# Reordering around the attention start, x2 split and dt scan, and a column-halved last batch of the down projection with its layer-norm statistics

A Trainium2 kernel in raw Bass, reviewed for correctness before it was run.

## The reference

~~~python
import numpy as np
import jax
import jax.numpy as jnp
def _softmax(x, axis=-1):
    return jax.nn.softmax(x, axis=axis)
def _gelu(x):
    return jax.nn.gelu(x, approximate=True)
def _silu(x):
    return jax.nn.silu(x)
def _sigmoid(x):
    return jax.nn.sigmoid(x)
def _layernorm(x, axis=-1, eps=1e-05):
    m = jnp.mean(x, axis=axis, keepdims=True)
    v = jnp.var(x, axis=axis, keepdims=True)
    return (x - m) / jnp.sqrt(v + eps)
def _scatter_add(tgt, idx, src, axis=0):
    return tgt.at[idx].add(src)
def _segment_sum(src, seg, n):
    return jax.ops.segment_sum(src, seg, n)
kernel_name = 'mk_decoder_postln_d1_seqx_r8_7bde76'
def setup_inputs(seed: int=0):
    np.random.seed(seed)
    _w = jnp.asarray
    def _rec_inputs():
        import jax
        import jax.numpy as jnp
        _rk = jax.random.key(seed)
        x = -0.0003929 + 0.9999 * jax.random.normal(jax.random.fold_in(_rk, 1), (8, 128, 512), jnp.float32)
        _lenS = 128 - jax.random.randint(jax.random.fold_in(_rk, 7), (8,), 0, max(1, 128 // 4) + 1, jnp.int32)
        _lenS2 = 128 - jax.random.randint(jax.random.fold_in(_rk, 8), (8,), 0, max(1, 128 // 4) + 1, jnp.int32)
        _ctx_1024P = jax.random.normal(jax.random.fold_in(_rk, 11), (8, 16, 128), jnp.float32)
        _ctx_1024c = jax.random.dirichlet(jax.random.fold_in(_rk, 511), 0.3 * jnp.ones((16,), jnp.float32), (8, 128))
        _ctx_1024t = jnp.einsum('bsk,bkd->bsd', _ctx_1024c, _ctx_1024P)
        _ctx_1024t = _ctx_1024t * jax.lax.rsqrt(jnp.mean(jnp.square(_ctx_1024t)) + 1e-12) * 0.953939
        ctx_1024 = -1.39393e-06 + 0.999914 * (_ctx_1024t + 0.3 * jax.random.normal(jax.random.fold_in(_rk, 611), (8, 128, 128), jnp.float32))
        _validS = jnp.arange(128)[None, :] < _lenS[:, None]
        _validS2 = jnp.arange(128)[None, :] < _lenS2[:, None]
        _causal = jnp.tril(jnp.ones((128, 128), dtype=bool))
        mask_SxS2_ff0 = jnp.where(jnp.ones((128, 128), dtype=bool), 0.0, -1000000000.0).astype(jnp.float32)
        return (x, ctx_1024, mask_SxS2_ff0)
    x, ctx_1024, mask_SxS2_ff0 = _rec_inputs()
    def _L0_attn_setup():
        import jax, jax.numpy as jnp
        import numpy as np
        B, S, HID = (2, 256, 512)
        H, P, N, G, K = (128, 64, 128, 8, 4)
        INTER = H * P
        CONV_DIM = INTER + 2 * G * N
        CHUNK = 128
        EPS = 1e-05
        DT_MIN, DT_MAX = (0.0, 100.0)
        def _segsum(a):
            c = a.shape[-1]
            s = jnp.cumsum(a, axis=-1)
            diff = s[..., :, None] - s[..., None, :]
            mask = jnp.tril(jnp.ones((c, c), dtype=bool))
            return jnp.where(mask, diff, -jnp.inf)
        key = jax.random.key(seed)
        ks = jax.random.split(key, 4)
        proj = INTER + CONV_DIM + H
        return {'x': jax.random.normal(ks[0], (B, S, HID), jnp.float32), 'in_proj_w': jax.random.normal(ks[1], (proj, HID), jnp.float32) * 0.02, 'conv_w': jax.random.normal(ks[2], (CONV_DIM, 1, K), jnp.float32) * 0.2, 'conv_b': jnp.zeros((CONV_DIM,), jnp.float32), 'dt_bias': jnp.ones((H,), jnp.float32), 'A_log': jnp.log(jnp.arange(1, H + 1, dtype=jnp.float32)), 'D': jnp.ones((H,), jnp.float32), 'norm_w': jnp.ones((INTER,), jnp.float32), 'out_proj_w': jax.random.normal(ks[3], (HID, INTER), jnp.float32) * 0.02}
    _L0_attn_all = _L0_attn_setup()
    _L0_attn_in = {k: v for k, v in _L0_attn_all.items() if k in ('in_proj_w', 'conv_w', 'conv_b', 'dt_bias', 'A_log', 'D', 'norm_w', 'out_proj_w')}
    del _L0_attn_all
    def _L0_xattn_setup():
        import math
        import jax, jax.numpy as jnp
        import numpy as np
        N_HEADS = 32
        N_KV_HEADS = 8
        N_REP = N_HEADS // N_KV_HEADS
        HEAD_DIM = 512 // N_HEADS
        key = jax.random.key(seed)
        kq, kk, kv = jax.random.split(key, 3)
        B, S, T = (2, 256, 256)
        q = jax.random.normal(kq, (B, S, N_HEADS * HEAD_DIM), dtype=jnp.float32)
        k = jax.random.normal(kk, (B, T, N_KV_HEADS * HEAD_DIM), dtype=jnp.float32)
        v = jax.random.normal(kv, (B, T, N_KV_HEADS * HEAD_DIM), dtype=jnp.float32)
        mask = jnp.zeros((S, T), dtype=jnp.float32)
        return {'q': q, 'k': k, 'v': v, 'start_pos': 0, 'mask': mask}
    _L0_xattn_all = _L0_xattn_setup()
    _L0_xattn_in = {k: v for k, v in _L0_xattn_all.items() if k in ()}
    del _L0_xattn_all
    def _L0_ffn_setup():
        import jax, jax.numpy as jnp
        import numpy as np
        HD, M = (512, 1792)
        key = jax.random.key(seed)
        k_x, k_g, k_u, k_d = jax.random.split(key, 4)
        scale = 1.0 / np.sqrt(HD)
        x = jax.random.normal(k_x, (4, 256, HD), dtype=jnp.float16)
        W_gate = jax.random.normal(k_g, (M, HD), dtype=jnp.float16) * jnp.float16(scale)
        W_up = jax.random.normal(k_u, (M, HD), dtype=jnp.float16) * jnp.float16(scale)
        W_down = jax.random.normal(k_d, (HD, M), dtype=jnp.float16) * jnp.float16(1.0 / np.sqrt(M))
        return {'x': x, 'W_gate': W_gate, 'W_up': W_up, 'W_down': W_down}
    _L0_ffn_all = _L0_ffn_setup()
    _L0_ffn_in = {k: v for k, v in _L0_ffn_all.items() if k in ('W_gate', 'W_up', 'W_down')}
    del _L0_ffn_all
    return {'x': x, 'ctx_1024': ctx_1024, 'mask_SxS2_ff0': mask_SxS2_ff0, 'L0_attn_in_proj_w': _L0_attn_in['in_proj_w'], 'L0_attn_conv_w': _L0_attn_in['conv_w'], 'L0_attn_conv_b': _L0_attn_in['conv_b'], 'L0_attn_dt_bias': _L0_attn_in['dt_bias'], 'L0_attn_A_log': _L0_attn_in['A_log'], 'L0_attn_D': _L0_attn_in['D'], 'L0_attn_norm_w': _L0_attn_in['norm_w'], 'L0_attn_out_proj_w': _L0_attn_in['out_proj_w'], 'L0_ffn_W_gate': _L0_ffn_in['W_gate'], 'L0_ffn_W_up': _L0_ffn_in['W_up'], 'L0_ffn_W_down': _L0_ffn_in['W_down']}
def reference(x, ctx_1024, mask_SxS2_ff0, L0_attn_in_proj_w, L0_attn_conv_w, L0_attn_conv_b, L0_attn_dt_bias, L0_attn_A_log, L0_attn_D, L0_attn_norm_w, L0_attn_out_proj_w, L0_ffn_W_gate, L0_ffn_W_up, L0_ffn_W_down):
    import jax
    import jax.numpy as jnp
    def _L0_attn_ref(x, in_proj_w, conv_w, conv_b, dt_bias, A_log, D, norm_w, out_proj_w):
        import jax, jax.numpy as jnp
        import numpy as np
        B, S, HID = (2, 256, 512)
        H, P, N, G, K = (128, 64, 128, 8, 4)
        INTER = H * P
        CONV_DIM = INTER + 2 * G * N
        CHUNK = 128
        EPS = 1e-05
        DT_MIN, DT_MAX = (0.0, 100.0)
        def _segsum(a):
            c = a.shape[-1]
            s = jnp.cumsum(a, axis=-1)
            diff = s[..., :, None] - s[..., None, :]
            mask = jnp.tril(jnp.ones((c, c), dtype=bool))
            return jnp.where(mask, diff, -jnp.inf)
        b, s, _ = x.shape
        proj = jnp.einsum('bsd,ed->bse', x, in_proj_w)
        gate = proj[..., :INTER]
        hBC = proj[..., INTER:INTER + CONV_DIM]
        dt = proj[..., INTER + CONV_DIM:]
        xc = jnp.transpose(hBC, (0, 2, 1))
        xc = jax.lax.conv_general_dilated(xc, conv_w, (1,), [(K - 1, 0)], dimension_numbers=('NCH', 'OIH', 'NCH'), feature_group_count=CONV_DIM)
        xc = xc + conv_b[None, :, None]
        hBC = jax.nn.silu(jnp.transpose(xc, (0, 2, 1)))
        hs = hBC[..., :INTER].reshape(b, s, H, P)
        Bm = hBC[..., INTER:INTER + G * N].reshape(b, s, G, N)
        Cm = hBC[..., INTER + G * N:].reshape(b, s, G, N)
        A = -jnp.exp(A_log)
        dt = jnp.clip(jax.nn.softplus(dt + dt_bias), DT_MIN, DT_MAX)
        rep = H // G
        Bh = jnp.repeat(Bm, rep, axis=2)
        Ch = jnp.repeat(Cm, rep, axis=2)
        nc = s // CHUNK
        xch = (hs * dt[..., None]).reshape(b, nc, CHUNK, H, P)
        Bc = Bh.reshape(b, nc, CHUNK, H, N)
        Cc = Ch.reshape(b, nc, CHUNK, H, N)
        A_dt = (dt * A).reshape(b, nc, CHUNK, H).transpose(0, 3, 1, 2)
        A_cum = jnp.cumsum(A_dt, axis=-1)
        L = jnp.exp(_segsum(A_dt))
        Y_diag = jnp.einsum('bzlhn,bzshn,bhzls,bzshp->bzlhp', Cc, Bc, L, xch)
        decay_states = jnp.exp(A_cum[..., -1:] - A_cum)
        states = jnp.einsum('bzlhn,bhzl,bzlhp->bzhpn', Bc, decay_states, xch)
        states_p = jnp.concatenate([jnp.zeros_like(states[:, :1]), states], axis=1)
        A_last = jnp.pad(A_cum[..., -1], ((0, 0), (0, 0), (1, 0)))
        decay_chunk = jnp.exp(_segsum(A_last))
        new_states = jnp.einsum('bhzc,bchpn->bzhpn', decay_chunk, states_p)
        prev = new_states[:, :-1]
        Y_off = jnp.einsum('bzlhn,bzhpn,bhzl->bzlhp', Cc, prev, jnp.exp(A_cum))
        Y = (Y_diag + Y_off).reshape(b, s, H, P) + hs * D[None, None, :, None]
        y = Y.reshape(b, s, INTER)
        g = y * jax.nn.silu(gate)
        gg = g.reshape(b, s, G, INTER // G)
        var = jnp.mean(gg * gg, axis=-1, keepdims=True)
        gg = gg * jax.lax.rsqrt(var + EPS)
        out = gg.reshape(b, s, INTER) * norm_w
        return jnp.einsum('bsi,oi->bso', out, out_proj_w)
    def _L0_xattn_ref(q, k, v, start_pos, mask):
        import math
        import jax, jax.numpy as jnp
        import numpy as np
        N_HEADS = 32
        N_KV_HEADS = 8
        N_REP = N_HEADS // N_KV_HEADS
        HEAD_DIM = 512 // N_HEADS
        b, s, _ = q.shape
        t = k.shape[1]
        xq = q.reshape(b, s, N_KV_HEADS, N_REP, HEAD_DIM)
        xk = k.reshape(b, t, N_KV_HEADS, HEAD_DIM)
        xv = v.reshape(b, t, N_KV_HEADS, HEAD_DIM)
        scores = jnp.einsum('bsgrd,btgd->bgrst', xq, xk) / math.sqrt(HEAD_DIM)
        scores = scores + mask
        probs = jax.nn.softmax(scores.astype(jnp.float32), axis=-1).astype(q.dtype)
        out = jnp.einsum('bgrst,btgd->bsgrd', probs, xv)
        return out.reshape(b, s, N_HEADS * HEAD_DIM)
    def _L0_ffn_ref(x, W_gate, W_up, W_down):
        import jax, jax.numpy as jnp
        import numpy as np
        HD, M = (512, 1792)
        gate = jnp.einsum('bsh,mh->bsm', x, W_gate)
        up = jnp.einsum('bsh,mh->bsm', x, W_up)
        h = jax.nn.silu(gate) * up
        out = jnp.einsum('bsm,hm->bsh', h, W_down)
        return out
    x = _layernorm(x + _L0_attn_ref(x, L0_attn_in_proj_w, L0_attn_conv_w, L0_attn_conv_b, L0_attn_dt_bias, L0_attn_A_log, L0_attn_D, L0_attn_norm_w, L0_attn_out_proj_w), axis=-1)
    x = _layernorm(x + _L0_xattn_ref(x, ctx_1024, ctx_1024, 0, mask_SxS2_ff0), axis=-1)
    x = _layernorm(x + _L0_ffn_ref(x, L0_ffn_W_gate, L0_ffn_W_up, L0_ffn_W_down), axis=-1)
    return x
_drawn_inputs = setup_inputs
def setup_inputs(seed=0):
    import zlib
    import numpy as np
    out = dict(_drawn_inputs(seed))
    spreads = {'mask_SxS2_ff0': (0.0, 0.783),
     'L0_attn_conv_b': (0.0, 0.1),
     'L0_attn_dt_bias': (1.0, 0.6),
     'L0_attn_D': (1.0, 0.2),
     'L0_attn_norm_w': (1.0, 0.2)}
    factors = {'L0_attn_A_log': 8.0}
    for name, (base, spread) in spreads.items():
        noise = np.random.default_rng([zlib.crc32(name.encode()), seed]).standard_normal(out[name].shape)
        drawn = base * np.exp(spread * noise) if base else spread * noise
        out[name] = jnp.asarray(drawn.astype(out[name].dtype))
    for name, factor in factors.items():
        out[name] = (out[name] * factor).astype(out[name].dtype)
    return out
~~~

## The kernel before

This version passed the check below.

Parts that the change does not touch are left out, as marked.

~~~python
from contextlib import ExitStack
import numpy as np
import concourse.bass as bass
from concourse import mybir
F32 = mybir.dt.float32
F32R = mybir.dt.float32r
F16 = mybir.dt.float16
BF16 = mybir.dt.bfloat16
ALU = mybir.AluOpType
ACT = mybir.ActivationFunctionType
AX = mybir.AxisListType
P = 128
BATCH = 8
SEQ = 128
HID = 512
TOK = BATCH * SEQ
KD = HID // P
HALF = 512
HB = HALF // SEQ
HEADS = 128
HD = 64
GROUPS = 8
TILES = HEADS * HD // P
TPG = TILES // GROUPS
TPH = 4
TAPS = 4
EPS = 1e-5
NEVER = -3.0e38
WARM = 14
GATE0, HS0, B0, C0, DT0 = 0, TILES, 2 * TILES, 2 * TILES + GROUPS, 2 * TILES + 2 * GROUPS
PER = TPG + 1
STEPS = GROUPS * PER
# ... lines 33 to 38 left out
KV = 8
REP = 4
AD = 16
FF = 1792
MT = FF // P
CHUNKS = BATCH * KD
VW = 32
X2_STEPS = (25, 27, 29, 31)
FAR = 3.0e38
def build(nc, x_nat, x_t, w_in, conv_w, conv_b, dt_bias, a_log, d_skip, norm_w, w_out, ctx_nat, ctx_t, attn_mask,
          w_gate, w_up, w_down, out):
    cum_dram = nc.dram_tensor("cum_scratch", [HEADS + 2, 2, HALF], F32).ap()
    ctx = ExitStack()
    with ctx:
        def sem(name):
            return ctx.enter_context(nc.semaphore(name))
        def sb(name, shape, dt, stack=ctx):
            return stack.enter_context(nc.sbuf_tensor(name, shape, dt))
        def bank(name):
            return ctx.enter_context(nc.psum_tensor(name, [P, HALF], F32))
# ... lines 59 to 107 left out
        v_ext = sb3("v_ext", [P, BATCH, KV, VW], F32)
        mask_sb = sb3("mask_sb", [P, SEQ], F32)
        kbd_mask = sb3("kbd_mask", [P, 2, REP], F32)
        k_bd0 = sb3("k_bd0", [P, REP, SEQ], F32)
        sb3("fill_x", [P, 376], F32)
        h_hi = sb3("h_hi", [P, MT, HALF], F32R)
        wd_sb = sb3("wd_sb", [P, MT, HID], F32R)
        sil = sb3("sil", [P, 2, HALF], F32)
        y_out = sb3("y_out", [P, 2, HID], F32)
        h_f = sb3("h_f", [P, 2, HALF], F32)
        wd_raw = sb3("wd_raw", [P, 2, HID], F16)
        sb3("fill_wo", [P, 512], F32)
        q_t = [sb3(f"q_t{i}", [P, KD, SEQ], F32) for i in range(2)]
        k_bd = [k_bd0, sb3("k_bd1", [P, REP, SEQ], F32)]
        pvs = [sb3(f"pvs{i}", [P, HALF], F32) for i in range(2)]
        att = sb3("att", [P, 2, 256], F32)
        rec = sb3("rec", [P, 2, REP, REP, 1], F32)
        neg_max = sb3("neg_max", [P, 3, 2 * REP], F32)
        stats = [sb3(f"stats{i}", [P, BATCH, 6], F32) for i in range(3)]
        mv = [sb3(f"mv{i}", [P, BATCH, 2], F32) for i in range(3)]
        rstd = [sb3(f"rstd{i}", [P, BATCH], F32) for i in range(3)]
        pr2 = sb3("pr2", [P, 2 * REP, SEQ], F32)
        pr_t2 = sb3("pr_t2", [P, 2, HALF], F32)
        sb3("fill_w", [P, 752], F32)
        pr = [sb3(f"pr{i}", [P, 2 * REP, SEQ], F32) for i in range(2)] + [pr2]
        pr_t = [sb3(f"pr_t{i}", [P, 2, HALF], F32) for i in range(2)] + [pr_t2]
        wg_sb = sb3("wg_sb", [P, MT, HID], F16)
        wu_sb = sb3("wu_sb", [P, MT, HID], F16)
        x2_hi = sb3("x2_hi", [P, KD, TOK], F16)
        x2_lo = sb3("x2_lo", [P, KD, TOK], F16)
        s3.close()
        s4 = ExitStack()
        h_lo = sb("h_lo", [P, MT, HALF], F32R, s4)
        s4.close()
        S = {n: sem(n) for n in (
            "passed", "id_zero", "ident_ok", "ones_ok", "ones_r_ok", "par_in", "x_in", "xt_in0", "xt_in1",
            "xt_in2", "xt_in3", "x_hi_ok", "x_lo_ok",
# ... lines 145 to 158 left out
        W_IN = [S["w_in0"], S["w_in1"]]
        BC_IN = [S["bc_in0"], S["bc_in1"]]
        WO_IN = [S["wo_in0"], S["wo_in1"]]
        WD_IN = [S["wd_in0"], S["wd_in1"]]
        Y_ST = [S["y_st0"], S["y_st1"]]
        XT_IN = [S[f"xt_in{k}"] for k in range(KD)]
# ... lines 165 to 189 left out
        S_PS = (ps_hs, ps_dec)
        LAST_PS = ps_hs + ps_gate + ps_dec + ps_gate
        PV_PS = ps_y[0]
        BACK_PS = ps_y[1]
# ... lines 194 to 274 left out
        def _(pool):
# ... lines 276 to 284 left out
            def split(s):
# ... lines 286 to 290 left out
                pool.wait_ge(S["w_hi_ok"], s + 1)
                w_lo_part(slot, slice(0, 2)).then_inc(S["w_lo_ok"], 1)
            def keep_causal(t, bh):
                wait_alone(pool, BC_IN[bh], 16 * t + 16)
# ... lines 295 to 297 left out
            def differences(t, bh):
# ... lines 299 to 302 left out
                start = half(neg_cum, bh)[:, :, 2 * t:2 * t + 2].rearrange("p b e -> p e b").unsqueeze(3)
                gp.tensor_tensor(part, part, start.broadcast_to([P, 2, HB, SEQ]), ALU.add).then_inc(S["bc_ok"], 1)
            def add_square(t, bh):
                wait_alone(pool, S["sq_ok"], 2 * t + bh + 1)
                part = sq_acc[:, bh * HALF:(bh + 1) * HALF]
                if t % TPG == 0:
                    if t:
                        wait_alone(pool, S["ss_ps"], t // TPG)
                    gp.tensor_copy(part, sq_tmp[:, bh, :]).then_inc(S["sq_add"], 1)
                else:
                    pool.wait_ge(S["sq_add"], 2 * t + bh - 1)
                    gp.tensor_tensor(part, part, sq_tmp[:, bh, :], ALU.add).then_inc(S["sq_add"], 1)
            pool.wait_ge(S["ones_ok"], 1)
            gp.tensor_copy(ones_r[:, :], ones[:, :]).then_inc(S["ones_r_ok"], 1)
# ... lines 317 to 323 left out
                gp.tensor_tensor(g_lo[:, 0, :], sq_acc[:, :], g_hi[:, 0, :].bitcast(F32), ALU.subtract)\
                    .then_inc(S["sqs_lo"], 1)
            pool.wait_ge(S["wdt_hi"], 1)
            w_lo_part(1, slice(0, 1)).then_inc(S["wdt_lo"], 1)
            pool.wait_ge(S["w_lo_ok"], 1)
            pool.wait_ge(S["ps_dt"], 2)
            split(1)
            pool.wait_ge(S["a_exp"], 1)
            gp.tensor_scalar(a_col[:, :], a_col[:, :], -1.0, None, ALU.mult).then_inc(S["dt_pool"], 1)
            pool.wait_ge(S["dt_dve"], 2)
            pool.wait_ge(S["dt_act"], 6)
            gp.tensor_tensor(dt_l, dt_l, dt_u, ALU.subtract).then_inc(S["dt_pool"], 1)
            pool.wait_ge(S["dt_pool"], 2)
            gp.tensor_tensor(dt_v, dt_v, dt_l, ALU.add).then_inc(S["dt_pool"], 1)
            pool.wait_ge(S["dt_pool"], 3)
            gp.tensor_scalar(dt_v, dt_v, 100.0, 0.0, ALU.min, ALU.max).then_inc(S["dt_pool"], 1)
            pool.wait_ge(S["dt_pool"], 4)
            gp.tensor_tensor(dt_u, dt_v, a_col[:, 0:1].broadcast_to([P, TOK]), ALU.mult).then_inc(S["dt_pool"], 1)
            split(2)
            for bh in range(2):
                keep_causal(0, bh)
                differences(0, bh)
            split(3)
            for s in range(STEPS):
                if 2 <= s < STEPS - 2:
                    split(s + 2)
                if holds_bc(s):
                    if s:
                        add_square(tile_at(s - 1), 0)
                        add_square(tile_at(s - 1), 1)
                        split_squares(s // PER - 1)
                    continue
                t = tile_at(s)
                j = t % TPH
                if t % TPG:
                    add_square(t - 1, 0)
                    add_square(t - 1, 1)
# ... lines 361 to 364 left out
                if j == 0 and t:
                    wait_alone(pool, S["o_ps"], BATCH * (t // TPH))
                wait_alone(pool, S["wo_sc_ok"], t + 1)
                gp.tensor_copy(wo_hi[:, j, :], wo_sc[:, t % 2, :]).then_inc(S["wo_hi_ok"], 1)
# ... lines 369 to 380 left out
            pool.wait_ge(S["kbd_m"], 2)
            gp.tensor_tensor(kbd_mask[:, 0, :], kbd_mask[:, 0, :], kbd_mask[:, 1, :], ALU.add).then_inc(S["kbd_m"], 1)
            pool.wait_ge(S["v_zero"], 1)
            gp.memset(v_ext[:, :, :, AD:AD + 1], 1.0).then_inc(S["v_ones"], 1)
# ... lines 385 to 389 left out
            pool.wait_ge(S["k_in"], 16 * 2 * REP)
            def powers(stage, cols):
                pool.wait_ge(S[f"mv{stage}"], cols.stop)
                gp.tensor_scalar(rstd[stage - 1][:, cols], mv[stage - 1][:, cols, 1], EPS, None, ALU.add)\
                    .then_inc(S[f"eps{stage}"], 1)
                pool.wait_ge(S[f"eps{stage}"], 1 + (cols.stop == BATCH))
                gp.tensor_tensor(rstd[stage - 1][:, cols], rstd[stage - 1][:, cols], minus_half[:, cols], ALU.pow)\
                    .then_inc(S[f"pow{stage}"], 1)
            for i in range(CHUNKS):
# ... lines 399 to 407 left out
                if i == 25:
                    powers(2, slice(0, HB))
            pool.wait_ge(S["acc_ok"], BATCH * GROUPS)
            pool.wait_ge(S["o_ps"], 2 * BATCH * GROUPS)
            for m in range(MT):
                wait_alone(pool, WD_IN[m % 2], 16 * (m // 2) + 16)
                gp.tensor_copy(wd_sb[:, m, :], wd_raw[:, m % 2, :]).then_inc(S["wd_ok"], 1)
            powers(2, slice(HB, BATCH))
        @block.scalar
        def _(act):
# ... lines 418 to 561 left out
            act.wait_ge(S["gate_ps"], 2 * STEPS)
            def root(stage, n, cols):
                act.wait_ge(S[f"var{stage}"], n + 1)
                part = rstd[stage - 1][:, cols]
                sc.activation(part, part, ACT.Sqrt).then_inc(S[f"root{stage}"], 1)
            def keep_queries(b):
                act.wait_ge(S["q_ps"], b + 1)
                need(act, S["s_ps"], 2 * KD * (b - 1))
                sc.activation(q_t[b % 2][:, :, :].rearrange("p k s -> p (k s)"), PV_PS[:, :], ACT.Copy,
                              scale=-AD ** -0.5).then_inc(S["q_sb"], 1)
            def exponentials(i, par):
                act.wait_ge(S["s_max"], 2 * i + par + 1)
                for r in range(REP):
# ... lines 575 to 581 left out
                sc.activation(pr_t[i % 3][:, 0, :], ps_gate[0][:, :], ACT.Copy).then_inc(S["pt_a"], 1)
            def keep_values(n):
                act.wait_ge(S["pv_ps"], 4 * n + 4)
                need(act, S["back_ps"], n - 1)
                sc.activation(pvs[n % 2][:, :], PV_PS[:, :], ACT.Copy).then_inc(S["pvs_ok"], 1)
            def x2_high(b, ps):
                act.wait_ge(S["x2_tr"], b + 1)
                sc.activation(x2_hi[:, :, b * SEQ:(b + 1) * SEQ], ps[:, :].rearrange("p (k s) -> p k s", k=KD),
                              ACT.Copy).then_inc(S["x2_hi_ok"], 1)
            root(1, 0, slice(0, 2))
            keep_queries(0)
            sc.activation(rstd[2][:, 0:1], ones[:, 0:1], ACT.Exp).then_inc(S["exp_table"], 1)
            act.wait_ge(S["g_ok"], 2 * TILES)
            for i in range(1, CHUNKS + 3):
                if 0 <= i - 3 < CHUNKS:
                    keep_turned(i - 3)
                if i % KD == 1 and 1 < i // KD + 1 < BATCH:
                    keep_queries(i // KD + 1)
                if i in X2_STEPS:
                    x2_high(X2_STEPS.index(i), BACK_PS)
                if i - 1 < CHUNKS:
                    exponentials(i - 1, 0)
                if i % 2 == 0 and i >= 6:
                    keep_values((i - 6) // 2)
                if i - 1 < CHUNKS:
                    exponentials(i - 1, 1)
                if i == 1:
                    keep_queries(1)
            def hidden(hf, m):
                i = hf * MT + m
                act.wait_ge(S["gate4_ps"], i + 1)
                need(act, S["h_ok"], i - 1)
                sc.activation(sil[:, i % 2, :], ps_hs[i % 2][:, :], ACT.Silu).then_inc(S["sil_ok"], 1)
                act.wait_ge(S["h_ok"], i + 1)
                sc.activation(h_hi[:, m, :], h_f[:, i % 2, :], ACT.Copy).then_inc(S["h_hi_ok"], 1)
            for hf in range(2):
                for m in range(MT):
                    hidden(hf, m)
                    if hf == 0 and m == 0:
                        keep_values(2 * BATCH - 1)
# ... lines 622 to 626 left out
        def _(dve):
# ... lines 628 to 635 left out
            def taps(s, sub, h):
# ... lines 637 to 639 left out
                for n in range(1, TAPS):
# ... lines 641 to 643 left out
                    v.scalar_tensor_tensor(out=dst, in0=src, scalar=cw[:, at, TAPS - 1 - n:TAPS - n], in1=dst,
                                           op0=ALU.mult, op1=ALU.add).then_inc(S["tap"], 1)
            def keep_cb(g, bh):
                dve.wait_ge(S["cb_ps"], 2 * g + bh + 1)
                need(dve, S["m_ok"], 4 * TPG * g)
                v.tensor_copy(flat(half(cb, bh)), ps_dec[bh][:, :]).then_inc(S["cb_sb"], 1)
            def add_group(g, b):
                need(dve, S["acc_ok"], BATCH * (g - 1) + b + 1)
                v.scalar_tensor_tensor(out=acc[:, b, :], in0=g_acc[:, b, :], scalar=rstd_g[:, b:b + 1],
                                       in1=acc[:, b, :], op0=ALU.mult, op1=ALU.add).then_inc(S["acc_ok"], 1)
            def invert_group(g):
                dve.wait_ge(S["rstd_root"], g + 1)
# ... lines 656 to 670 left out
            def combine(t, bh):
# ... lines 672 to 674 left out
                v.scalar_tensor_tensor(out=y, in0=flat(half(hs[slot], bh)), scalar=d_col[:, t:t + 1], in1=y,
                                       op0=ALU.mult, op1=ALU.add).then_inc(S["t_ok"], 1)
                dve.wait_ge(S["t_ok"], 2 * t + bh + 1)
                dve.wait_ge(S["sg_ok"], 2 * t + bh + 1)
# ... lines 679 to 685 left out
            dve.wait_ge(S["dt_act"], 3)
            v.tensor_scalar(dt_w, dt_u, 1.0, None, ALU.add).then_inc(S["dt_dve"], 1)
            dve.wait_ge(S["dt_dve"], 1)
            v.scalar_tensor_tensor(out=dt_u, in0=dt_w, scalar=-1.0, in1=dt_u, op0=ALU.add, op1=ALU.subtract)\
                .then_inc(S["dt_dve"], 1)
            taps(0, 0, 0)
            taps(0, 0, 1)
# ... lines 693 to 789 left out
            g_low(TILES - 1, 1)
            def row_stats(stage, b):
                v.bn_stats(stats[stage - 1][:, b, :], acc[:, b, :]).then_inc(S[f"st{stage}"], 1)
                dve.wait_ge(S[f"st{stage}"], b + 1)
                v.bn_aggr(mv[stage - 1][:, b, :], stats[stage - 1][:, b, :]).then_inc(S[f"mv{stage}"], 1)
            def variances(stage, n, cols):
                dve.wait_ge(S[f"mv{stage}"], cols.stop)
                v.tensor_scalar(rstd[stage - 1][:, cols], mv[stage - 1][:, cols, 1], EPS, None, ALU.add)\
                    .then_inc(S[f"var{stage}"], 1)
            def inverses(stage, n, cols):
                dve.wait_ge(S[f"root{stage}"], n + 1)
                v.reciprocal(rstd[stage - 1][:, cols], rstd[stage - 1][:, cols]).then_inc(S[f"inv{stage}"], 1)
                dve.wait_ge(S[f"inv{stage}"], n + 1)
            def normed(stage, b, dst):
# ... lines 804 to 808 left out
            dve.wait_ge(S["w_lo_ok"], STEPS)
            def first_part(b):
                add_group(GROUPS - 1, b)
            def second_part(b):
                dve.wait_ge(S["o_ps"], BATCH * (2 * GROUPS - 1) + b + 1)
                dve.wait_ge(S["acc_ok"], BATCH * (GROUPS - 1) + b + 1)
                v.scalar_tensor_tensor(out=acc[:, b, :], in0=LAST_PS[b][:, :], scalar=rstd_g[:, b:b + 1],
                                       in1=acc[:, b, :], op0=ALU.mult, op1=ALU.add).then_inc(S["gacc_ok"], 1)
            def first_stats(b):
                dve.wait_ge(S["gacc_ok"], BATCH * (2 * GROUPS - 1) + b + 1)
                row_stats(1, b)
            dve.wait_ge(S["m3_in"], 16)
            v.tensor_scalar(mask_sb[:, :], mask_sb[:, :], -1.0, None, ALU.mult).then_inc(S["m3_neg"], 1)
            for b in range(BATCH):
# ... lines 823 to 825 left out
                v.tensor_tensor_reduce(out=sq_tmp[:, b // HB, cols], in0=ps_dec[b // HB][:, cols], in1=ident[:, :],
                                       scale=1.0, scalar=0.0, op0=ALU.mult, op1=ALU.add,
                                       accum_out=rstd_g[:, b:b + 1]).then_inc(S["ss_diag"], 1)
            dve.wait_ge(S["ss_diag"], BATCH * GROUPS)
            v.tensor_scalar(rstd_g[:, :], rstd_g[:, :], 1.0 / (TPG * P), EPS, ALU.mult, ALU.add)\
                .then_inc(S["rstd_v"], 1)
            dve.wait_ge(S["gacc_ok"], BATCH * (2 * GROUPS - 1))
            invert_group(GROUPS - 1)
            for b in range(2):
                first_part(b)
                second_part(b)
                first_stats(b)
            variances(1, 0, first_two)
            first_part(2)
            second_part(2)
            inverses(1, 0, first_two)
            normed(1, 0, acc[:, 0, :]).then_inc(S["x1_ok"], 1)
            for b in range(3, 5):
                first_part(b)
                second_part(b)
            normed(1, 1, acc[:, 1, :]).then_inc(S["x1_ok"], 1)
            first_part(5)
            second_part(5)
            first_part(6)
            first_part(7)
            second_part(6)
            dve.wait_ge(S["m3_neg"], 1)
            dve.wait_ge(S["silu_ok"], conv_at(STEPS - 1) + 2)
            dve.wait_ge(S["tr_ok"], 2 * TILES)
            def masked(i, par):
                dve.wait_ge(S["s_ps"], 2 * i + par + 1)
                need(dve, S["pt_ps"], 2 * (i - 3) + par + 1)
                for r in range(REP):
                    n = par * REP + r
                    last = v.tensor_tensor_reduce(
                        out=pr[i % 3][:, n, :], in0=S_PS[i % 2][par][:, r * SEQ:(r + 1) * SEQ], in1=mask_sb[:, :],
                        scale=1.0, scalar=FAR, op0=ALU.add, op1=ALU.min, accum_out=neg_max[:, i % 3, n:n + 1])
                last.then_inc(S["s_max"], 1)
            def keep_turned(i):
                dve.wait_ge(S["pt_ps"], 2 * i + 2)
                need(dve, S["pv_ps"], 2 * (i - 3) + 2)
                v.tensor_copy(pr_t[i % 3][:, 1, :], ps_gate[1][:, :]).then_inc(S["pt_v"], 1)
            def attended(b, o):
                n = 2 * b + o
# ... lines 870 to 876 left out
                dve.wait_ge(S["att_ok"], n + 1)
                cols = slice(o * 256, (o + 1) * 256)
                v.tensor_tensor(acc[:, b, cols], acc[:, b, cols], att[:, o, :], ALU.add).then_inc(S["xa_ok"], 1)
            def batch_done(b):
                attended(b, 1)
                dve.wait_ge(S["xa_ok"], 2 * b + 2)
                row_stats(2, b)
            def x2_low(b, ps):
                dve.wait_ge(S["x2_hi_ok"], b + 1)
                cols = slice(b * SEQ, (b + 1) * SEQ)
                v.tensor_tensor(x2_lo[:, :, cols], ps[:, :].rearrange("p (k s) -> p k s", k=KD), x2_hi[:, :, cols],
                                ALU.subtract).then_inc(S["x2_lo_ok"], 1)
            for i in range(CHUNKS + 3):
                if i >= 3:
                    keep_turned(i - 3)
                if i < CHUNKS:
                    masked(i, 0)
                    if i == 0:
                        second_part(7)
                    if i in X2_STEPS:
                        x2_low(X2_STEPS.index(i), BACK_PS)
                    masked(i, 1)
                if i + 2 < BATCH:
                    first_stats(i + 2)
                if i % 2 == 0 and i >= 8:
                    n = (i - 8) // 2
                    if n % 2:
                        batch_done(n // 2)
                    else:
                        attended(n // 2, 0)
                if (i + 1) % KD == 0 and (i + 1) // KD + 1 < BATCH:
                    b = (i + 1) // KD + 1
                    dve.wait_ge(S["pow1"], 1 + b // HB)
                    normed(1, b, acc[:, b, :]).then_inc(S["x1_ok"], 1)
                if i == 23:
                    dve.wait_ge(S["pow2"], 1)
                if i + 2 in X2_STEPS:
                    b = X2_STEPS.index(i + 2)
                    normed(2, b, acc[:, b, :]).then_inc(S["x2_ok"], 1)
            dve.wait_ge(S["kbd_ok"], CHUNKS)
            dve.wait_ge(S["o_ps"], 2 * BATCH * GROUPS)
            dve.wait_ge(S["wo_lo_ok"], TILES)
            for hf in range(2):
                for m in range(MT):
# ... lines 921 to 927 left out
                    if i == 10:
                        dve.wait_ge(S["pv_ps"], 2 * CHUNKS)
                    v.tensor_tensor(h_lo[:, m, :], h_f[:, i % 2, :], h_hi[:, m, :].bitcast(F32), ALU.subtract)\
                        .then_inc(S["h_lo_ok"], 1)
                    if hf:
                        continue
                    if m == 0:
                        attended(BATCH - 1, 0)
                    if m == 2:
                        batch_done(BATCH - 1)
                    if m == 4:
                        dve.wait_ge(S["pow2"], 2)
                    if m in (4, 5):
                        for b in range(2 * m - 4, 2 * m - 2):
                            normed(2, b, acc[:, b, :]).then_inc(S["x2_ok"], 1)
                    if 6 <= m < 6 + HB:
                        x2_low(m - 6 + HB, ps_gate[m % 2])
                for n in range(hf * HB, hf * HB + HB):
                    dve.wait_ge(S["dn_ps"], n + 1)
                    dve.wait_ge(S["x2_ok"], n + 1)
                    v.tensor_tensor(acc[:, n, :], acc[:, n, :], ps_y[n % 2][:, :], ALU.add).then_inc(S["r_ok"], 1)
                    dve.wait_ge(S["r_ok"], n + 1)
                    row_stats(3, n)
                    variances(3, n, slice(n, n + 1))
                    inverses(3, n, slice(n, n + 1))
                    need(dve, Y_ST[n % 2], 16 * (n // 2))
                    normed(3, n, y_out[:, n % 2, :]).then_inc(S["y_ok"], 1)
        @block.tensor
        def _(pe):
            def heads(s, h):
                project(pe, ps_hs[h], s % 2, 0, h).then_inc(S["hs_ps"], 1)
            def gates(s, h):
                project(pe, ps_gate[h], s % 2, 1, h).then_inc(S["gate_ps"], 1)
            def free_hs(s):
                pe.wait_ge(S["tap"], 3 if s == 0 else 3 * conv_at(s) + 6)
            def free_gate(s, h):
                if holds_bc(s):
                    pe.wait_ge(S["tap"], 3 * (conv_at(s) + 2 + h) + 3)
                elif h == 0:
                    pe.wait_ge(S["xdt_ok"], 2 * tile_at(s) + 2)
            def cb_products(s):
                g = s // PER
                for bh in range(2):
                    pe.wait_ge(S["silu_ok"], conv_at(s) + 2 + bh + 1)
                    need(pe, S["m_ok"], 4 * TPG * g)
                    for b in range(bh * HB, (bh + 1) * HB):
                        mm = pe.matmul(ps_dec[bh][:, (b % HB) * SEQ:(b % HB + 1) * SEQ], hs[s % 2][:, b, :],
                                       sg[s % 2][:, b, :], start=True, stop=True)
                    mm.then_inc(S["cb_ps"], 1)
            def turn_all(src, done):
                for h in range(2):
                    for b in range(HB):
                        at = (h * HB + b) * SEQ
                        mm = pe.transpose(ps_y[h][:, b * P:(b + 1) * P], src[:, at:at + SEQ], ident[:, :])
                    mm.then_inc(S[done], 1)
            def transposes(s):
                t = tile_at(s)
                pe.wait_ge(S["silu_ok"], conv_at(s) + 2)
                pe.wait_ge(S["sg_ok"], 2 * t + 2)
                for r in range(2):
                    for b in range(HB):
                        mm = pe.transpose(ps_gate[r][:, b * P:(b + 1) * P], hs[s % 2][:, r * HB + b, :], ident[:, :])
                    mm.then_inc(S["tr_ok"], 1)
            def outputs(t, bh):
                pe.wait_ge(S["m_ok"], 4 * t + 2 * bh + 2)
# ... lines 993 to 1000 left out
                for b in range(HB):
                    for e in range(2):
                        mm = pe.matmul(ps_y[bh][e * HD:(e + 1) * HD, b * SEQ:(b + 1) * SEQ],
                                       xdt[:, bh * HB + b, e * HD:(e + 1) * HD], m_sb[:, 2 * bh + e, b, :],
                                       start=True, stop=True)
                mm.then_inc(S["y_ps"], 1)
            def out_products(b, j, ps):
                cols = slice(b * SEQ, (b + 1) * SEQ)
# ... lines 1009 to 1011 left out
            def square_sums(g):
                pe.wait_ge(S["sqs_lo"], g + 1)
                pe.wait_ge(S["ones_r_ok"], 1)
                for h in range(2):
                    cols = slice(h * HALF, (h + 1) * HALF)
                    pe.matmul(ps_y[h][:, :], ones_r[:, :], g_hi[:, 0, cols], start=True, stop=False)
                    mm = pe.matmul(ps_y[h][:, :], ones_r[:, :], g_lo[:, 0, cols], start=False, stop=True)
                mm.then_inc(S["ss_ps"], 1)
            pe.wait_ge(S["ones_ok"], 1)
            for n in range(WARM):
                pe.matmul(ps_dec[1][:, 0:P], ones[:, :], ones[:, :], start=True, stop=True)
            pe.wait_ge(S["wdt_lo"], 1)
            for k in range(KD):
                pe.wait_ge(S["x_lo_ok"], k + 1)
                for h in range(2):
                    mm = project(pe, ps_y[h], 1, 0, h, (k,))
                    if k == KD - 1:
                        mm.then_inc(S["ps_dt"], 1)
            pe.wait_ge(S["w_lo_ok"], 1)
            for h in range(2):
# ... lines 1032 to 1034 left out
            def group_products(t):
# ... lines 1036 to 1045 left out
                for b in range(2, BATCH):
                    ps = ps_hs[b % 2][:, :]
                    if b == HB:
                        pe.wait_ge(S["g_lo_ok"], 2 * t + 2)
                    pe.wait_ge(S["gacc_ok"], done + b - 1)
                    for n in range(TPH - 1):
                        out_products(b, n, ps)
                    out_products(b, TPH - 1, ps).then_inc(S["o_ps"], 1)
            def last_products(batches, ns):
                for b in batches:
                    for n in ns:
                        mm = out_products(b, n, LAST_PS[b][:, :])
                        if n == TPH - 1:
                            mm.then_inc(S["o_ps"], 1)
            def earlier_squares(t):
                pe.wait_ge(S["sq_add"], 2 * t)
# ... lines 1062 to 1069 left out
            for s in range(STEPS):
                more = s + 1 < STEPS
                t = tile_at(s)
                if more:
# ... lines 1074 to 1090 left out
                    if s == 0:
                        pe.wait_ge(S["dt_tok_ok"], 2)
                        pe.wait_ge(S["dt_dve"], 2 + BATCH)
                        turn_all(dt_w, "cum_tr")
                    free_gate(s, 1)
# ... lines 1096 to 1115 left out
            pe.wait_ge(S["g_lo_ok"], 2 * t - 2)
            pe.wait_ge(S["wo_lo_ok"], t - 1)
            last_products((0, 1), (0, 1))
            pe.wait_ge(S["xdt_ok"], 2 * t + 1)
            last_products((2,), (0, 1))
            outputs(t, 0)
            pe.wait_ge(S["xdt_ok"], 2 * t + 2)
            last_products((3,), (0, 1))
            outputs(t, 1)
            earlier_squares(t)
            last_squares(t)
            pe.wait_ge(S["wo_lo_ok"], t + 1)
            pe.wait_ge(S["g_lo_ok"], 2 * t + 1)
            last_products((0,), (2, 3))
            last_products((1,), (2, 3))
            last_products((2, 3), (2, 3))
            pe.wait_ge(S["g_lo_ok"], 2 * t + 2)
            pe.wait_ge(S["ss_diag"], BATCH * GROUPS)
            last_products((4, 5), range(TPH))
            def turn_queries(b):
                pe.wait_ge(S["x1_ok"], b + 1)
                need(pe, S["q_sb"], b)
                need(pe, S["pvs_ok"], 2 * b - 4)
                for k in range(KD):
                    mm = pe.transpose(PV_PS[:, k * P:(k + 1) * P], acc[:, b, k * P:(k + 1) * P], ident[:, :])
                mm.then_inc(S["q_ps"], 1)
            def scores(i):
                b, c = i // KD, i % KD
                pe.wait_ge(S["q_sb"], b + 1)
                pe.wait_ge(S["kbd_ok"], i + 1)
                need(pe, S["s_max"], 2 * (i - 2) + 2)
                for par in range(2):
                    rows = slice(64 * par, 64 * par + 64)
                    pe.matmul(S_PS[i % 2][par][:, :], q_t[b % 2][rows, c, :],
                              k_bd[i % 2][rows, :, :].rearrange("p r t -> p (r t)"), start=True, stop=True)\
                        .then_inc(S["s_ps"], 1)
            def turn_probs(i):
                for par in range(2):
                    pe.wait_ge(S["p_exp"], 2 * i + par + 1)
                    need(pe, S[("pt_a", "pt_v")[par]], i)
                    for r in range(REP):
                        mm = pe.transpose(ps_gate[par][:, r * SEQ:(r + 1) * SEQ], pr[i % 3][:, par * REP + r, :],
                                          ident[:, :])
                    mm.then_inc(S["pt_ps"], 1)
            def values(n):
                need(pe, S["pvs_ok"], n)
# ... lines 1162 to 1170 left out
            def turn_values(n):
# ... lines 1172 to 1178 left out
                for r in range(REP):
                    mm = pe.transpose(BACK_PS[:, r * SEQ:(r + 1) * SEQ], pvs[n % 2][:, r * SEQ:(r + 1) * SEQ], ident[:, :])
                mm.then_inc(S["back_ps"], 1)
            def turn_x2(b, ps):
                pe.wait_ge(S["x2_ok"], b + 1)
                for k in range(KD):
                    mm = pe.transpose(ps[:, k * P:(k + 1) * P], acc[:, b, k * P:(k + 1) * P], ident[:, :])
                mm.then_inc(S["x2_tr"], 1)
            def hidden_part(hf, m, w, ps, done):
                i = hf * MT + m
                need(pe, S["h_ok"], i - 1)
                for k in range(KD):
                    for part, x2 in enumerate((x2_hi, x2_lo)):
                        mm = pe.matmul(ps[i % 2][:, :], w[:, m, k * P:(k + 1) * P],
                                       x2[:, k, hf * HALF:(hf + 1) * HALF],
                                       start=(k == 0 and part == 0), stop=(k == KD - 1 and part == 1))
                mm.then_inc(S[done], 1)
            kept = BATCH * (2 * GROUPS - 1)
            turn_queries(0)
            pe.wait_ge(S["gacc_ok"], kept + 3)
            last_products((6,), range(TPH))
            pe.wait_ge(S["rstd_v"], GROUPS)
            scores(0)
            pe.wait_ge(S["gacc_ok"], kept + 4)
            last_products((7,), range(TPH))
            pe.wait_ge(S["v_ok"], 1)
            pe.wait_ge(S["gacc_ok"], kept + 6)
            for i in range(CHUNKS):
                if i == 2:
                    pe.wait_ge(S["gacc_ok"], kept + BATCH)
                if i + 1 < CHUNKS:
                    scores(i + 1)
                if i % 2 and i >= 5:
                    values((i - 5) // 2)
                if i >= 2:
                    turn_probs(i - 2)
                if i % 2 and i >= 7:
                    turn_values((i - 7) // 2)
                if i % KD == 0 and i // KD + 1 < BATCH:
                    turn_queries(i // KD + 1)
                if i + 1 in X2_STEPS:
                    pe.wait_ge(S["att_ok"], (i - 8) // 2 + 1)
                    turn_x2(X2_STEPS.index(i + 1), BACK_PS)
            def hidden(hf, m):
                hidden_part(hf, m, wg_sb, ps_hs, "gate4_ps")
                hidden_part(hf, m, wu_sb, ps_dec, "up4_ps")
            pe.wait_ge(S["s_max"], 2 * CHUNKS)
            pe.wait_ge(S["x2_lo_ok"], HB)
            pe.wait_ge(S["wg_in"], 16)
# ... lines 1228 to 1239 left out
            for hf in range(2):
                if hf:
                    pe.wait_ge(S["x2_lo_ok"], BATCH)
                for m in range(3 * (1 - hf), MT):
                    hidden(hf, m)
                    if hf == 0 and 6 <= m < 6 + HB:
                        if m < 8:
                            pe.wait_ge(S[("pt_a", "pt_v")[m % 2]], CHUNKS)
                        else:
                            pe.wait_ge(S["x2_lo_ok"], m - 3)
                        turn_x2(m - 6 + HB, ps_gate[m % 2])
                pe.wait_ge(S["wd_ok"], MT)
                for b in range(HB):
                    n = hf * HB + b
                    if n == 0:
                        pe.wait_ge(S["pvs_ok"], 2 * BATCH)
                    if n == 1:
                        pe.wait_ge(S["att_ok"], 2 * BATCH)
                    need(pe, S["r_ok"], n - 1)
                    for m in range(MT):
                        if b == 0:
                            pe.wait_ge(S["h_lo_ok"], hf * MT + m + 1)
                        for part, hh in enumerate((h_hi, h_lo)):
                            mm = pe.matmul(ps_y[b % 2][:, :], hh[:, m, b * SEQ:(b + 1) * SEQ], wd_sb[:, m, :],
                                           start=(m == 0 and part == 0), stop=(m == MT - 1 and part == 1))
                    mm.then_inc(S["dn_ps"], 1)
def kernel(x, ctx_1024, mask_SxS2_ff0, L0_attn_in_proj_w, L0_attn_conv_w, L0_attn_conv_b, L0_attn_dt_bias, L0_attn_A_log,
           L0_attn_D, L0_attn_norm_w, L0_attn_out_proj_w, L0_ffn_W_gate, L0_ffn_W_up, L0_ffn_W_down):
    import concourse.bacc as bacc
    from concourse.bass_utils import run_bass_kernel_spmd
    def lay(a):
        return np.ascontiguousarray(a)
    x = np.asarray(x).reshape(TOK, HID)
    conv_tiles = TILES + 2 * GROUPS
    arrays = {
        "x_nat": lay(x),
        "x_t": lay(x.reshape(TOK, KD, P).transpose(2, 1, 0)),
        "w_in": lay(np.asarray(L0_attn_in_proj_w).reshape(-1, P, KD, P).transpose(0, 3, 2, 1)),
# ... lines 1278 to 1292 left out
    args = [nc.dram_tensor(name, a.shape, mybir.dt.from_np(a.dtype), kind="ExternalInput").ap()
            for name, a in arrays.items()]
    out = nc.dram_tensor("out", [BATCH, SEQ, HID], F32, kind="ExternalOutput").ap()
# ... lines 1296 to 1299 left out
~~~

## The change

The change shortens exposed stretches of the schedule. The first scores are issued before the last two output-projection batches, the softmax work on DVE and ACT goes ahead of the x2 high/low split, and Pool lets the dt scan finish before its third weight split. For the last batch, the down projection runs as two 256-column halves, so that DVE can add the residual and take `bn_stats` on the first half while PE computes the second. `half_stats` holds the two partial statistics, and one `bn_aggr` merges them.

~~~diff
--- before.py
+++ after.py
@@ -122,8 +122,9 @@
         pvs = [sb3(f"pvs{i}", [P, HALF], F32) for i in range(2)]
         att = sb3("att", [P, 2, 256], F32)
         rec = sb3("rec", [P, 2, REP, REP, 1], F32)
         neg_max = sb3("neg_max", [P, 3, 2 * REP], F32)
+        half_stats = sb3("half_stats", [P, 2, 6], F32)
         stats = [sb3(f"stats{i}", [P, BATCH, 6], F32) for i in range(3)]
         mv = [sb3(f"mv{i}", [P, BATCH, 2], F32) for i in range(3)]
         rstd = [sb3(f"rstd{i}", [P, BATCH], F32) for i in range(3)]
         pr2 = sb3("pr2", [P, 2 * REP, SEQ], F32)
@@ -338,8 +339,9 @@
             pool.wait_ge(S["dt_pool"], 3)
             gp.tensor_scalar(dt_v, dt_v, 100.0, 0.0, ALU.min, ALU.max).then_inc(S["dt_pool"], 1)
             pool.wait_ge(S["dt_pool"], 4)
             gp.tensor_tensor(dt_u, dt_v, a_col[:, 0:1].broadcast_to([P, TOK]), ALU.mult).then_inc(S["dt_pool"], 1)
+            pool.wait_ge(S["dt_dve"], 2 + BATCH)
             split(2)
             for bh in range(2):
                 keep_causal(0, bh)
                 differences(0, bh)
@@ -596,12 +598,12 @@
                 if 0 <= i - 3 < CHUNKS:
                     keep_turned(i - 3)
                 if i % KD == 1 and 1 < i // KD + 1 < BATCH:
                     keep_queries(i // KD + 1)
+                if i - 1 < CHUNKS:
+                    exponentials(i - 1, 0)
                 if i in X2_STEPS:
                     x2_high(X2_STEPS.index(i), BACK_PS)
-                if i - 1 < CHUNKS:
-                    exponentials(i - 1, 0)
                 if i % 2 == 0 and i >= 6:
                     keep_values((i - 6) // 2)
                 if i - 1 < CHUNKS:
                     exponentials(i - 1, 1)
@@ -846,10 +848,8 @@
             normed(1, 1, acc[:, 1, :]).then_inc(S["x1_ok"], 1)
             first_part(5)
             second_part(5)
             first_part(6)
-            first_part(7)
-            second_part(6)
             dve.wait_ge(S["m3_neg"], 1)
             dve.wait_ge(S["silu_ok"], conv_at(STEPS - 1) + 2)
             dve.wait_ge(S["tr_ok"], 2 * TILES)
             def masked(i, par):
@@ -891,12 +891,15 @@
                     keep_turned(i - 3)
                 if i < CHUNKS:
                     masked(i, 0)
                     if i == 0:
+                        second_part(6)
+                        first_part(7)
+                    masked(i, 1)
+                    if i == 0:
                         second_part(7)
                     if i in X2_STEPS:
                         x2_low(X2_STEPS.index(i), BACK_PS)
-                    masked(i, 1)
                 if i + 2 < BATCH:
                     first_stats(i + 2)
                 if i % 2 == 0 and i >= 8:
                     n = (i - 8) // 2
@@ -944,11 +947,22 @@
                         x2_low(m - 6 + HB, ps_gate[m % 2])
                 for n in range(hf * HB, hf * HB + HB):
                     dve.wait_ge(S["dn_ps"], n + 1)
                     dve.wait_ge(S["x2_ok"], n + 1)
-                    v.tensor_tensor(acc[:, n, :], acc[:, n, :], ps_y[n % 2][:, :], ALU.add).then_inc(S["r_ok"], 1)
-                    dve.wait_ge(S["r_ok"], n + 1)
-                    row_stats(3, n)
+                    if n == BATCH - 1:
+                        for c in range(2):
+                            cols = slice(c * HID // 2, (c + 1) * HID // 2)
+                            dve.wait_ge(S["dn_ps"], n + c + 1)
+                            v.tensor_tensor(acc[:, n, cols], acc[:, n, cols], ps_y[n % 2][:, cols], ALU.add)\
+                                .then_inc(S["r_ok"], 1)
+                            dve.wait_ge(S["r_ok"], n + c + 1)
+                            v.bn_stats(half_stats[:, c, :], acc[:, n, cols]).then_inc(S["st3"], 1)
+                        dve.wait_ge(S["st3"], n + 2)
+                        v.bn_aggr(mv[2][:, n, :], half_stats[:, :, :]).then_inc(S["mv3"], 1)
+                    else:
+                        v.tensor_tensor(acc[:, n, :], acc[:, n, :], ps_y[n % 2][:, :], ALU.add).then_inc(S["r_ok"], 1)
+                        dve.wait_ge(S["r_ok"], n + 1)
+                        row_stats(3, n)
                     variances(3, n, slice(n, n + 1))
                     inverses(3, n, slice(n, n + 1))
                     need(dve, Y_ST[n % 2], 16 * (n // 2))
                     normed(3, n, y_out[:, n % 2, :]).then_inc(S["y_ok"], 1)
@@ -1130,9 +1144,9 @@
             last_products((1,), (2, 3))
             last_products((2, 3), (2, 3))
             pe.wait_ge(S["g_lo_ok"], 2 * t + 2)
             pe.wait_ge(S["ss_diag"], BATCH * GROUPS)
-            last_products((4, 5), range(TPH))
+            last_products((4,), range(TPH))
             def turn_queries(b):
                 pe.wait_ge(S["x1_ok"], b + 1)
                 need(pe, S["q_sb"], b)
                 need(pe, S["pvs_ok"], 2 * b - 4)
@@ -1194,12 +1208,13 @@
                                        start=(k == 0 and part == 0), stop=(k == KD - 1 and part == 1))
                 mm.then_inc(S[done], 1)
             kept = BATCH * (2 * GROUPS - 1)
             turn_queries(0)
+            last_products((5,), range(TPH))
+            pe.wait_ge(S["gacc_ok"], kept + 2)
+            scores(0)
             pe.wait_ge(S["gacc_ok"], kept + 3)
             last_products((6,), range(TPH))
-            pe.wait_ge(S["rstd_v"], GROUPS)
-            scores(0)
             pe.wait_ge(S["gacc_ok"], kept + 4)
             last_products((7,), range(TPH))
             pe.wait_ge(S["v_ok"], 1)
             pe.wait_ge(S["gacc_ok"], kept + 6)
@@ -1255,8 +1270,18 @@
                         pe.wait_ge(S["pvs_ok"], 2 * BATCH)
                     if n == 1:
                         pe.wait_ge(S["att_ok"], 2 * BATCH)
                     need(pe, S["r_ok"], n - 1)
+                    if n == BATCH - 1:
+                        for c in range(2):
+                            cols = slice(c * HID // 2, (c + 1) * HID // 2)
+                            for m in range(MT):
+                                for part, hh in enumerate((h_hi, h_lo)):
+                                    mm = pe.matmul(ps_y[b % 2][:, cols], hh[:, m, b * SEQ:(b + 1) * SEQ],
+                                                   wd_sb[:, m, cols],
+                                                   start=(m == 0 and part == 0), stop=(m == MT - 1 and part == 1))
+                            mm.then_inc(S["dn_ps"], 1)
+                        continue
                     for m in range(MT):
                         if b == 0:
                             pe.wait_ge(S["h_lo_ok"], hf * MT + m + 1)
                         for part, hh in enumerate((h_hi, h_lo)):
~~~

## The check

The check is the build for the chip, then a run in the instruction-level simulator with its race detector on. The run must end, and the outputs must be finite and agree with the reference within bounds. The ways it can end:

A. it passes
B. a data race: two accesses to the same memory (SBUF, PSUM or DRAM) that nothing orders, a PSUM bank conflict among them
C. a semaphore race: a wait that different increments can meet, or an increment or clear that is not ordered with a wait and can change what the wait sees
D. deadlock or hang: instructions wait on each other for ever, whether the build finds the cycle, the simulator stops, or the run times out
E. NaN or inf turns up in an output or on the way
F. wrong values: finite, but they differ from the reference by more than the check allows
G. a read of memory that was never written or still holds another tile's data, or an access out of bounds
H. the build refuses the kernel: no space, an operand or instruction that the hardware rules do not allow, or a check of the builder such as low-precision accumulation
I. the chip stops the program with an error

## The review, before the run

**Last batch, PSUM (highest risk).** For n = 7, b is 3, so both halves go to `ps_y[b % 2][:, cols]`, which is `ps_y[1]`. That tensor is one bank, [P, 512] F32, or 2 KiB per partition.
- PE increments `dn_ps` to 8 after columns 0–255. It then starts 28 matmuls into columns 256–511 with no wait between the halves.
- DVE passes `dve.wait_ge(S["dn_ps"], n + c + 1)` at 8 and reads `ps_y[n % 2][:, cols]` for columns 0–255.
- The only PE wait is `need(pe, S["r_ok"], n - 1)`, that is `r_ok` ≥ 6, and it precedes both halves. Nothing orders the second half's writes against the first half's read.
- The columns are disjoint, but the bank and all four quadrants are the same. The Trainium skill's PSUM page says that two engines on one bank and quadrant collide even at disjoint columns.
- The overlap is likely: DVE may start as soon as the first half ends, while PE still has 28 matmuls to run.
- The visible handovers elsewhere are by whole bank: `S_PS[i % 2][par]`, `ps_gate[par]`, `LAST_PS[b]`, and `ps_y[n % 2]` for n < 7.
- Values alone would survive. `start=True` on the second half clears written bits, not the first half's finished data.

**Last batch, counts.**
- `dn_ps` reaches 9, with waits at 8 and 9.
- `r_ok` reaches 8 and then 9, each waited on before `bn_stats`.
- `st3` is 7 after n = 6, then 8 and 9, and `n + 2` is 9.
- `mv3` reaches 8, which is `cols.stop`.
- `bn_aggr` over [P, 2, 6] merges the statistics of the two 256-element halves into the same population variance.

**SBUF layout.** `half_stats` adds 48 bytes ahead of `fill_w`, which was not reduced.
- From `h_hi` through `fill_w` the old sizes sum to 98304 bytes, exactly 96 KiB, so the fillers align overlays. `pr`, `pr_t`, `wg_sb`, `wu_sb`, `x2_hi` and `x2_lo` all move by at least 48 bytes.
- Parts of `pr` and `pr_t` seem to lie over `hs` and `sg`. The `silu_ok` and `tr_ok` waits before `masked`, and ACT's `g_ok` wait, cover both.
- The tails of `wg_sb` and `wu_sb`, loaded by DMA, now reach at least 48 bytes further. The omitted DMA waits must cover that, so this is a second possible race.
- Capacity could also be tight, since the visible later-stage tensors alone are large.

**First scores.** `scores(0)` writes `ps_hs[0]` and `ps_hs[1]`, last read by `second_part(0)` and `second_part(1)`.
- `gacc_ok` ≥ kept + 2 covers both reads. It also implies the dropped `rstd_v` wait, through DVE order and `invert_group`.
- Batch 5 writes `ps_dec[1]` after the `ss_diag` wait.
- Batches 6 and 7 reuse the `ps_gate` banks behind kept + 3 and kept + 4.
- `scores(1)` needs `ps_dec` free, which kept + 6 gives. `turn_probs(0)` needs kept + 8, waited on at i = 2.

**Deadlock there.** `x1_ok` = 1 comes before `second_part(5)` on DVE, so moving batch 5 after `turn_queries(0)` closes no cycle. `masked(0, 0)` needs only `scores(0)`, which does not need batch 6 or 7. `first_part(7)` still precedes `second_part(7)`, and the `acc_ok` numbers keep their order. `g_acc` lies under `h_hi`, not under `pr`.

**x2 order.** At i = 25, `masked(25, 1)` needs `scores(25)` and `turn_probs(22)`. PE issues both in its trip 24, before `turn_x2`. ACT's `exponentials(24, 0)` needs `masked(24, 0)`, which is already done. Steps 27, 29 and 31 repeat this.

**Pool's dt wait.** PE already waits for `dt_dve` ≥ 2 + BATCH during step 0, before it needs the third split. The new wait therefore adds no visible cycle.

The place that deserves the least trust is the bank shared between `ps_y[1]`'s two halves. The main doubt is whether the detector judges PSUM by bank or by bytes.

A 0.28, B 0.60, C 0.01, D 0.03, E 0.01, F 0.02, G 0.01, H 0.03, I 0.01

Forecast: B

## The result

The version failed with a data race.

~~~text
PsumBankConflict: PSUM bank conflict (core 0): DVE READ(ps_y1) and the earlier PE WRITE(ps_y1) both use PSUM bank 7, partitions 0-31, and nothing orders them: the earlier instruction is PE instruction #7882 and engine DVE is only synchronized with PE instructions through #7862. Two engines may not access one 2048-byte PSUM bank within the same 32-partition quadrant at the same time, reads included and whether or not their bytes overlap (here partitions 0-127 on PE and 0-127 on DVE): the bank is one single-ported RAM per partition and the hardware does not arbitrate. On trn2 the NEFF runs to completion and NRT reports TRAINIUM_NC_ERROR_TYPE_PSUM_COLLISION (NRT_EXEC_COMPLETED_WITH_ERR, code 1004), a colliding read can return corrupted data and a colliding Activation or DVE write is mostly dropped; measured for every pairing of a PE write, an Activation read or write and a DVE read or write in one block, clean across quadrants and across banks. Order the two with a semaphore wait, or put them on different banks. (neuron-cc's scheduler fences such pairs, in a pass concourse does not run; Tile serializes the accesses to each PSUM bank.)
Prior Instruction I-20241 :  PE Matmult out=[dt.float32@ps_y1_set+256:[[512, 128], [1, 256]]] in=[dt.float32r@wd_sb_set+4864:[[7168, 128], [1, 256]], dt.float32r@h_lo_set+4992:[[7168, 128], [1, 128]]] start_tensor_calc=False stop_tensor_calc=False tile_size=(128, 128) tile_position=(0, 0) 
Current Instruction I-10991 : DVE TensorTensor wait:S[dn_ps]>=8 out=[dt.float32@acc_set+3584:[[4096, 128], [1, 256]]] in=[dt.float32@acc_set+3584:[[4096, 128], [1, 256]], dt.float32@ps_y1_set:[[512, 128], [1, 256]]] op=AluOpType.add  update:S[r_ok]++1
~~~

## The repair

A later version passed the same check. Against the failing version:

~~~diff
--- before.py
+++ after.py
@@ -946,19 +946,19 @@
                     if 6 <= m < 6 + HB:
                         x2_low(m - 6 + HB, ps_gate[m % 2])
                 for n in range(hf * HB, hf * HB + HB):
                     dve.wait_ge(S["dn_ps"], n + 1)
                     dve.wait_ge(S["x2_ok"], n + 1)
                     if n == BATCH - 1:
                         for c in range(2):
                             cols = slice(c * HID // 2, (c + 1) * HID // 2)
                             dve.wait_ge(S["dn_ps"], n + c + 1)
-                            v.tensor_tensor(acc[:, n, cols], acc[:, n, cols], ps_y[n % 2][:, cols], ALU.add)\
+                            v.tensor_tensor(acc[:, n, cols], acc[:, n, cols], ps_gate[c][:, cols], ALU.add)\
                                 .then_inc(S["r_ok"], 1)
                             dve.wait_ge(S["r_ok"], n + c + 1)
                             v.bn_stats(half_stats[:, c, :], acc[:, n, cols]).then_inc(S["st3"], 1)
                         dve.wait_ge(S["st3"], n + 2)
                         v.bn_aggr(mv[2][:, n, :], half_stats[:, :, :]).then_inc(S["mv3"], 1)
                     else:
                         v.tensor_tensor(acc[:, n, :], acc[:, n, :], ps_y[n % 2][:, :], ALU.add).then_inc(S["r_ok"], 1)
                         dve.wait_ge(S["r_ok"], n + 1)
                         row_stats(3, n)
@@ -1270,19 +1270,19 @@
                         pe.wait_ge(S["pvs_ok"], 2 * BATCH)
                     if n == 1:
                         pe.wait_ge(S["att_ok"], 2 * BATCH)
                     need(pe, S["r_ok"], n - 1)
                     if n == BATCH - 1:
                         for c in range(2):
                             cols = slice(c * HID // 2, (c + 1) * HID // 2)
                             for m in range(MT):
                                 for part, hh in enumerate((h_hi, h_lo)):
-                                    mm = pe.matmul(ps_y[b % 2][:, cols], hh[:, m, b * SEQ:(b + 1) * SEQ],
+                                    mm = pe.matmul(ps_gate[c][:, cols], hh[:, m, b * SEQ:(b + 1) * SEQ],
                                                    wd_sb[:, m, cols],
                                                    start=(m == 0 and part == 0), stop=(m == MT - 1 and part == 1))
                             mm.then_inc(S["dn_ps"], 1)
                         continue
                     for m in range(MT):
                         if b == 0:
                             pe.wait_ge(S["h_lo_ok"], hf * MT + m + 1)
                         for part, hh in enumerate((h_hi, h_lo)):
                             mm = pe.matmul(ps_y[b % 2][:, :], hh[:, m, b * SEQ:(b + 1) * SEQ], wd_sb[:, m, :],
~~~

## Which parts matter

Each of these was run through the same check:

- only the part of the repair at lines 955 to 955 (from `v.tensor_tensor(acc[:, n, cols], acc[:, n, cols], ps_y[n % 2][:, cols]`) of the failing version: gave wrong values ("output 0 (8, 128, 512): relative error 3.100e-01 (under 2e-2 is asked for); farthest at (7, 40, 441): 1.0571824312210083 for -2.8298535346984863")
- only the part of the repair at lines 1279 to 1279 (from `mm = pe.matmul(ps_y[b % 2][:, cols], hh[:, m, b * SEQ:(b + 1) * SEQ],`) of the failing version: gave wrong values ("output 0 (8, 128, 512): relative error 2.520e-01 (under 2e-2 is asked for); farthest at (7, 65, 297): -1.1837434768676758 for 2.0910415649414062")

## Why

**The fault.** For the last batch n = 7 and b = 3, so `ps_y[b % 2][:, cols]` and `ps_y[n % 2][:, cols]` are both `ps_y[1]`. This is one [P, 512] F32 tensor, which fills one 2048-byte bank (bank 7 in the message). The halving splits the work by columns, and both column halves stay in that bank.

**Order of events.**
- PE waits once, at `need(pe, S["r_ok"], n - 1)`, for `r_ok` ≥ 6.
- PE runs 14 × 2 = 28 matmuls into columns 0–255. The last one raises `dn_ps` to 8.
- PE goes straight on to 28 matmuls into columns 256–511. No wait stands between the two trips of `for c in range(2)`.
- DVE passes `dve.wait_ge(S["dn_ps"], n + c + 1)` at 8 for c = 0 and reads columns 0–255 of the same bank.

So DVE's read is ordered after the first half. Nothing orders it against the second half's writes.

**The message, decoded.**
- The DVE instruction carries `wait:S[dn_ps]>=8` and writes `acc_set+3584`. Since 3584 = 7 × 512, it is n = 7, c = 0.
- The PE instruction writes `ps_y1_set+256`, so it is c = 1.
- Its `wd_sb` offset is 4864 = 9 × 512 + 256, and its `h_lo` offset is 4992 = 9 × 512 + 3 × 128. It is therefore m = 9, b = 3, second part.
- Counting from one, that is the 2 × 9 + 2 = 20th matmul of the second half. The message puts it at #7882 and DVE's knowledge of PE at #7862, a gap of 20. This fits #7862 being the last matmul of the first half, the one that raised `dn_ps` to 8.

The bytes read and the bytes written are disjoint. The tool judges by bank and quadrant, and says so: "reads included and whether or not their bytes overlap".

**The repair.** Both changed lines replace `ps_y[...]` with `ps_gate[c]`, one on DVE and one on PE. The first half now lies in one bank and the second in another, so DVE reads `ps_gate[0]` while PE writes `ps_gate[1]`. The overlap is kept and the conflict is gone, so this is a cure and does not merely silence the check.

The two banks are free by then. Their last visible use is `turn_x2(m - 6 + HB, ps_gate[m % 2])` in the first half of the tokens, read back by the x2 split. Before its second pass PE runs `pe.wait_ge(S["x2_lo_ok"], BATCH)`. `x2_low` itself waits on `x2_hi_ok`, so the high parts have been read as well. The visible matmuls of the hidden layer use `ps_hs` and `ps_dec`.

**Both lines are needed.**
- With only the DVE line changed, DVE read `ps_gate` while PE's products went to `ps_y[1]`. That gave wrong values, farthest at batch 7.
- With only the PE line changed, DVE read `ps_y[1]`, where batch 5's product was the last written. That also gave wrong values, farthest at batch 7.

Both runs are reported as wrong values and not as a bank conflict, as expected once the two engines no longer share the bank.

**What has nothing to do with it.** The passing version keeps `half_stats` and its shift of the SBUF layout. It also keeps the earlier `scores(0)`, the moved `x2_high` and `x2_low`, the new Pool wait, and the merged `bn_aggr`.

**Not settled.** No run shows whether the failing version's values would have been right had it been allowed to finish. A wait on `r_ok` between the two halves on PE would also order the pair, at the cost of part of the overlap; not run.

## On a chip

Yes, it would do harm wherever the two accesses really overlap. The Trainium skill's PSUM page reports that a TensorE write and a VectorE read in one bank and quadrant, disjoint columns included, raise `PSUM_COLLISION` (status 1004) and that colliding reads mostly return wrong data. This kernel was not run on a chip.

## The review in hindsight

The review named the right place and letter. The deciding step was to set b = 3 and n = 7 into both index expressions, find `ps_y[1]` on each side, and note that the only PE wait "precedes both halves".

It left open whether the detector judges by bytes or by bank, and the message answers that it judges by bank. Its other race suspicion, the longer tails of `wg_sb` and `wu_sb`, is closed by the repaired version, which passed with the same `half_stats` shift.

One real flaw is the sentence "Values alone would survive". It holds for the written bits and the byte ranges, but not for a colliding read, which the tool message says can return corrupted data.

## What to carry to other kernels

When a matmul output is cut into column pieces so that a reader can start early, check that each piece has its own PSUM bank. Disjoint columns of one bank, on the same 32-partition quadrant, are still a conflict between PE and the reader when nothing orders the two. A semaphore raised after one piece does not order the reader against the writer's next piece, so look for what holds that next piece back. When moving a piece to another bank, change writer and reader together and find the wait that shows the new bank's last reader is done.
